# A change to a kernel

A Trainium2 kernel in raw Bass. Each change is traced through the code before it is run; then its result is given, and at the end why.

## The inputs

From the reference program:

~~~python
kernel_name = 'mk_xattn_ffn_d2_seqx_r8_266f6f'
~~~

The reference program's inputs, by name, type and shape:

~~~text
x: float32 [16, 56, 512]
ctx_4096: float32 [16, 1500, 512]
L0_xattn_conv_w: float32 [1, 2, 7]
L0_xattn_bn_gamma: float32 [1]
L0_xattn_bn_beta: float32 [1]
L0_ffn_router_w: float32 [512, 16]
L0_ffn_router_b: float32 [16]
L0_ffn_router_bias: float32 [16]
L0_ffn_ew1: float32 [16, 512, 128]
L0_ffn_eb1: float32 [16, 128]
L0_ffn_ew2: float32 [16, 512, 128]
L0_ffn_eb2: float32 [16, 128]
L0_ffn_ew3: float32 [16, 128, 512]
L0_ffn_eb3: float32 [16, 512]
L0_ffn_sw1: float32 [512, 256]
L0_ffn_sb1: float32 [256]
L0_ffn_sw2: float32 [512, 256]
L0_ffn_sb2: float32 [256]
L0_ffn_sw3: float32 [256, 512]
L0_ffn_sb3: float32 [512]
L1_xattn_Wq: float32 [512, 512]
L1_xattn_bq: float32 [512]
L1_xattn_Wk: float32 [512, 512]
L1_xattn_bk: float32 [512]
L1_ffn_W_base: float32 [512, 512]
L1_ffn_b_base: float32 [512]
L1_ffn_W_gate: float32 [8, 512]
L1_ffn_W_thr: float32 [512]
L1_ffn_b_thr: float32 [1]
L1_ffn_A_w: float32 [8, 16, 512]
L1_ffn_B_w: float32 [8, 512, 16]
~~~

## The kernel

This version passes the check below. Parts that the changes do not touch are left out, as marked.

~~~python
from contextlib import ExitStack
import concourse.bass as bass
from concourse import mybir
F32 = mybir.dt.float32
I32 = mybir.dt.int32
U32 = mybir.dt.uint32
BF16 = mybir.dt.bfloat16
ALU = mybir.AluOpType
ACT = mybir.ActivationFunctionType
AX = mybir.AxisListType
P = 128
BIG = 3.4028235e38
EPS = 1e-5
class Chain:
    def __init__(self, eng, sem, base=0):
        self.eng, self.sem, self.base, self.n = eng, sem, base, 0
    def step(self, ins):
        self.n += 1
        return ins.then_inc(self.sem, 1)
    def settle(self, upto=None):
        self.eng.wait_ge(self.sem, self.base + (self.n if upto is None else upto))
    def link(self, ins):
        self.step(ins)
        self.settle()
def bass_xattn_ffn_layers(nc, A, out):
    x_dram, ctx_dram = A["x"], A["ctx_4096"]
    B, C, D = x_dram.shape
    S = ctx_dram.shape[1]
    KD = D // P
    E, INTER = A["L0_ffn_ew1"].shape[0], A["L0_ffn_ew1"].shape[2]
    SP = 125
# ... lines 32 to 35 left out
    R = 64
    T = B // 2
    TOK = B * R
    NB = (2 * B * C - E) // P + E
    TOPK = 34
    NS = 40
    ES = E + 2
    GR = 4
# ... lines 44 to 46 left out
    with ctx:
        def sb(name, shape, dt=F32):
            return ctx.enter_context(nc.sbuf_tensor(name, shape, dt))
# ... lines 50 to 53 left out
        bank = [PS3[:, 0, :], PS3[:, 1, :], PS3[:, 2, :]] + [t[:, :] for t in PS]
        xnat = sb("xnat", [P, T, D])
        normed = sb("normed", [P, T, D])
        xnT = sb("xnT", [P, KD, TOK])
        spare = xnT[:, :, :].rearrange("p k n -> p (k n)")
        crucial = normed[:, :, :].rearrange("p t d -> p (t d)").rearrange("p (k n) -> p k n", k=KD)
# ... lines 60 to 63 left out
        wq = work[:, 0:2048].rearrange("p (k n) -> p k n", k=KD)
        wk = work[:, 2048:4096].rearrange("p (k n) -> p k n", k=KD)
# ... lines 66 to 83 left out
        hsh = sb("hsh", [P, 2048])
# ... lines 85 to 96 left out
        mq = sb("mq", [P, KD, D])
        wbT = sb("wbT", [P, KD, D])
        agT = sb("agT", [P, KD, P + 9])
        bT = sb("bT", [P, D])
# ... lines 101 to 112 stand in the diff
        okay = sb("okay", [P, KD], I32)
        thr_ns = [tail[:, 288 + 8 * n:296 + 8 * n].rearrange("p (a k) -> p a k", a=2) for n in range(2)]
        full = sb("full", [P, KD])
# ... lines 116 to 118 left out
        ident = sb("ident", [P, P])
        pathmean = sb("pathmean", [P, P])
        ones = sb("ones", [P, P])
# ... lines 122 to 142 left out
        cw_bc = sb("cw_bc", [P, 16])
        bthr_bc = sb("bthr_bc", [P, 1])
        cols12 = sb("cols12", [P, 12])
        b12 = sb("b12", [P, 2, ES])
        uv = sb("uv", [P, 2, KD])
# ... lines 148 to 154 stand in the diff
        bnmv = sb("bnmv", [P, T, 2])
        lnv = sb("lnv", [P, T])
        lns = sb("lns", [P, T])
        lnr = sb("lnr", [P, T])
        top = sb("top", [P, KD, NS])
        sel = [sb(f"sel{n}", [P, KD, C]) for n in range(2)]
        f1 = sb("f1", [P, KD, C])
        f2 = sb("f2", [P, KD, C])
# ... lines 163 to 170 stand in the diff
        so_far = top[:, :, :].rearrange("p k n -> p (k n)")[:, 0:T * E]
        place, second_gate = (a[:, :, :].rearrange("p k c -> p (k c)")[:, 0:T * E].rearrange("p (t e) -> p t e", t=T) for a in (f1, f2))
        gate = cand[:, :, :].rearrange("p k c -> p (k c)")[:, 0:T * ES].rearrange("p (t e) -> p t e", t=T)
# ... lines 174 to 179 left out
        ctxT = [late[:, SJ * D + s * KD * S:SJ * D + (s + 1) * KD * S].rearrange("p (k s) -> p k s", k=KD) for s in range(2)]
        gateT = work[0:E + 1, 0:TOK]
# ... lines 182 to 194 stand in the diff
            hwT_done hwT_evac fin_done fin_added stored last_var last_root last_ready last_turned last_xT_evac pre_dve pre_cc logits_exp stats_done dve_qb""".split()
# ... lines 196 to 205 left out
        def _(sp):
            sp.dma_start(ident[:, :], A["ident"]).then_inc(s["ident_loaded"], 16)
            def rows_load(dst, src, loaded):
                for rows in (slice(0, SPLIT), slice(SPLIT, SP)):
                    sp.dma_start(dst[rows], src[rows]).then_inc(loaded, 16)
# ... lines 211 to 213 left out
            for g in range(SG):
# ... lines 215 to 220 stand in the diff
                             x_dram.rearrange("(t j) c d -> j c t d", j=2)[j]).then_inc(s["x_loaded"], 16)
            ctx_load(1, 1)
            sp.dma_start(pathmean[:, :], A["pathmean"]).then_inc(s["const_loaded"], 16)
            sp.dma_start(lower[:, :], A["lower"]).then_inc(s["const_loaded"], 16)
# ... lines 225 to 232 stand in the diff
                            A["L1_ffn_B_w"][:, c * P:(c + 1) * P, :].rearrange("e p r -> p e r"))
            def small_weights():
                weights(rw[:, :, :], A["L0_ffn_router_w"].rearrange("(k p) n -> p k n", p=P))
                weights(eb3[0:E, :], A["L0_ffn_eb3"])
                weights(eb3[E:E + 1, :], row(A["L0_ffn_sb3"]))
# ... lines 238 to 246 stand in the diff
            def row_weights():
                load(rows12[0:4, :], A["L1_ffn_W_thr"].rearrange("(k p) -> k p", p=P))
# ... lines 249 to 267 left out
            sp.wait_ge(s["flag_ready"], 1)
            with sp.If(sp.value_load(flag[0:1, 0:1], min_val=0, max_val=1) > 0):
                for p in range(2):
                    rows_load(slot[p], ctx_dram[p].rearrange("(j p) d -> p j d", p=SP), fb_loaded[p])
                with sp.Fori(1, T) as i:
# ... lines 273 to 292 stand in the diff
            for n in range(NB):
                sp.wait_ge(s["yb_ready"], n + 1)
                sp.dma_start(ys[n * P:(n + 1) * P, :], yb[n % 4]).then_inc(yb_stored[n % 4], 16)
            sp.wait_ge(s["experts_done"], 1)
            sp.dma_start(base_bc, row(A["L1_ffn_b_base"]).broadcast_to([P, D])).then_inc(s["bias_loaded"], 16)
            def cslot_load(b, n, h):
                src = ctx_dram[b].rearrange("(p j) d -> p j d", p=SP)
# ... lines 300 to 308 left out
            with sp.Fori(0, T // 2 - 1) as i:
                for p in range(2):
                    for h in range(2):
                        sp.wait_ge(s[("o_half", "o_done")[h]], 2 * i + p + 1 + 2 * h)
                        for a in range(2):
                            cslot_load(4 * i + 2 * p + a + 4, 2 * p + a, h)
            for t in range(T):
                sp.wait_ge(s["fin_added"], t + 1)
                for j in range(2):
                    sp.dma_start(out[2 * t + j], xnat[R * j:R * j + C, t, :]).then_inc(s["stored"], 16)
            sp.wait_ge(s["stored"], 32 * T)
        @block.gpsimd
# ... lines 321 to 331 stand in the diff
                cols = bass.ds(b * R, C)
                pool.tensor_tensor(crucial[:, :, cols], sel[p][:, :, :], xnT[:, :, cols], ALU.mult).then_inc(s["pool_cr"], 1)
                pool.wait_ge(s["pool_cr"], b + 1)
                pool.sem_inc(s["pool_over"], 1)
                pool.tensor_tensor(xnT[:, :, cols], xnT[:, :, cols], crucial[:, :, cols], ALU.subtract).then_inc(s["pool_sel"], 1)
# ... lines 337 to 355 left out
            def base_bias(t):
                pool.wait_ge(s["last_ready"], t + 1)
                rows = xnat[:, bass.ds(t, 1), :]
# ... lines 359 to 370 left out
        def _(act):
            act.sem_inc(s["tp_evac"], 4)
# ... lines 373 to 380 stand in the diff
            def evac(b, p, m, order=ORDER):
                g = order[m]
                act.wait_ge(s["tp_done"], b * KD * SG + m + 1)
                act.activation(ctxT[p][:, g // SG, (g % SG) * GW:(g % SG + 1) * GW],
                               bank[m % 4][:, 0:GW], ACT.Copy).then_inc(s["tp_evac"], 1)
            def partial_copy(b, hp):
                act.wait_ge(s["sums_done"], b * HALVES + hp + 1)
                act.activation(partial[hp % 2], bank[4 + hp % 2][:, 0:2 * P], ACT.Copy).then_inc(s["partial_ready"], 1)
# ... lines 389 to 424 left out
            with act.If(act.value_load(flag[0:1, 0:1], min_val=0, max_val=1) > 0):
                act.sem_inc(s["fb_evac"], 4)
                with act.Fori(0, T) as i:
                    for p in range(2):
                        act.wait_ge(s["ctxT_free"], 2 * i + p + 1)
                        for g in range(KD * SG):
# ... lines 431 to 436 stand in the diff
            def pre_wait():
                n[0] += 1
                act.wait_ge(s["pre_done"], n[0])
                return bank[4 + (n[0] - 1) % 4]
            b = pre_wait()
# ... lines 442 to 448 stand in the diff
            b = pre_wait()
            pre(cols12[:, :], b[:, 0:12])
            pre(b12[:, 0, :], b[:, 16:16 + ES])
# ... lines 452 to 469 stand in the diff
                act.wait_ge(s["h_done"], n + 1)
# ... lines 471 to 495 left out
            for h in range(2):
# ... lines 497 to 503 stand in the diff
                    act.wait_ge(s["lnT_done"], 2 * T + t + 1)
                    act.activation(xnT[:, :, t * P:(t + 1) * P], bank[1 + t % 2].rearrange("p (k n) -> p k n", k=KD),
                                   ACT.Copy).then_inc(s["lnT_evac"], 1)
# ... lines 507 to 574 left out
        def _(pe):
            pe.sem_inc(s["o_done"], 2)
            pe.sem_inc(s["s_done"], 4)
            def mm(o, l, r, first, last):
                return pe.matmul(o, l, r, start=first, stop=last)
# ... lines 580 to 647 left out
            with pe.If(pe.value_load(flag[0:1, 0:1], min_val=0, max_val=1) > 0):
                with pe.Fori(0, T) as i:
                    for p in range(2):
                        pe.wait_ge(fb_loaded[p], (i + 1) * 32)
                        for g in range(KD * SG):
                            pe.wait_ge(s["fb_evac"], (2 * i + p) * KD * SG + g + 1)
                            for q in range(4):
# ... lines 655 to 660 stand in the diff
                if n[0] >= 4:
                    pe.wait_ge(s["pre_evac"], freed[n[0] % 4])
                build(bank[4 + n[0] % 4]).then_inc(s["pre_done"], 1)
                n[0] += 1
                job.total += evacs
                freed[(n[0] - 1) % 4] = job.total
# ... lines 667 to 688 left out
            def j_mq(x):
                def build(b):
                    for k in range(KD):
# ... lines 692 to 703 stand in the diff
            job(1, j_aw)
            job(1, j_bw)
            for k in range(KD):
# ... lines 707 to 734 stand in the diff
                    ins = mm(bank[0][:, t * E:(t + 1) * E], xnT[:, k, t * P:(t + 1) * P], rw[:, k, :], k == 0, k == KD - 1)
# ... lines 736 to 739 left out
            ins.then_inc(s["router_done"], 1)
# ... lines 741 to 749 left out
            def shared_out(t):
# ... lines 751 to 754 left out
                cols = slice((t % 4) * P, (t % 4 + 1) * P)
# ... lines 756 to 762 stand in the diff
            flat = lambda a: a.rearrange("p t e -> p (t e)")
            mm(bank[7][:, 0:T * E], tri, flat(picked), True, False)
            mm(bank[7][:, 0:T * E], ones[:, :], so_far, False, True)
            mm(bank[7][:, T * E:T * E + E], ones[:, :], counted[:, T - 1:T * E:T], True, True).then_inc(s["ranks_done"], 1)
# ... lines 767 to 896 left out
            def attention(pair, p, loads, first=False):
# ... lines 898 to 926 left out
                for j in range(SJ):
                    if j % 4 == 0:
                        pe.wait_ge(s["pt_evac"], pair * SG + j // 4 + 1)
                    for a in range(2):
                        rows = slice(R * a, R * a + R)
# ... lines 932 to 952 left out
        def _(dve):
            ln = Chain(dve, s["dve_ln"])
            def layernorm(stage, stats=True):
                if stats:
                    for t in range(T):
                        ln.step(dve.bn_stats(bnst[:, t, :], xnat[:, t, :]))
                    ln.settle()
                for t in range(T):
                    ln.step(dve.bn_aggr(bnmv[:, t, :], bnst[:, t, :]))
                ln.settle()
                dve.tensor_scalar(lnv[:, :], bnmv[:, :, 1], EPS, None, ALU.add).then_inc(s["ln_var"], 1)
                dve.wait_ge(s["ln_root"], stage + 1)
                ln.link(dve.reciprocal(lnr[:, :], lns[:, :]))
                for t in range(T):
                    dve.tensor_scalar(normed[:, t, :], xnat[:, t, :], bnmv[:, t, 0:1], lnr[:, t:t + 1],
                                      ALU.subtract, ALU.mult).then_inc(s["ln_ready"], 1)
            dve.sem_inc(s["ctxT_free"], 2)
            dve.wait_ge(s["ident_loaded"], 16)
            ini = Chain(dve, s["pre_dve"])
            dve.tensor_copy(identb[:, :], ident[:, :]).then_inc(s["bf_ready"], 1)
            dve.memset(onesb[:, :], 1.0).then_inc(s["bf_ready"], 1)
            for k in range(KD):
# ... lines 975 to 980 stand in the diff
                dve.sem_inc(s["wait_over"], 1)
# ... lines 982 to 1001 left out
                    dve.tensor_scalar(above[k][:, 0:S], ctxT[p][:, k, :], ladder[p][:, k, w:w + 1], None, ALU.is_gt).then_inc(s["cmp_done"], 1)
# ... lines 1003 to 1013 left out
            def search(b, p, first=False, last=False):
# ... lines 1015 to 1017 left out
                def step(n, h, between=None):
                    w = 4 >> n
                    ks = slice(2 * h, 2 * h + 2)
                    counts = bank[6 + h][:, 0:2]
                    dve.wait_ge(s["counts_done"], b * HALVES + 2 * n + h + 1)
                    ch.step(dve.tensor_scalar(okay[:, ks], counts, TOPK - 0.5, None, ALU.is_lt))
                    judged = ch.n
                    if pieces:
                        pieces.pop(0)()
                    if between:
                        between(ch, 1 - p, sorted_to[0])
                        sorted_to[0] = ch.n
                    ch.settle(judged)
                    over_wait()
                    ch.step(dve.copy_predicated(ladder[p][:, ks, 0:w], okay[:, ks].unsqueeze(2).broadcast_to([P, 2, w]),
                                                ladder[p][:, ks, w:2 * w]))
                    halved = ch.n
                    ch.step(dve.copy_predicated(thr_ns[p][:, 1, ks], okay[:, ks], counts))
                    ch.settle(halved)
# ... lines 1037 to 1091 left out
            dve.wait_ge(s["pool_sel"], B + 2)
            ini.link(dve.tensor_scalar(full[:, :], full[:, :], TOPK - 0.5, None, ALU.is_gt))
            ini.link(dve.scalar_tensor_tensor(out=full[:, :], in0=past_least[:, :], scalar=2.0 * TOPK - S - 0.5, in1=full[:, :],
                                              op0=ALU.is_lt, op1=ALU.add))
            ini.link(dve.tensor_reduce(fsum[:, :], full[:, :], AX.X, ALU.add))
# ... lines 1097 to 1102 stand in the diff
                fb0.link(dve.tensor_tensor(xnT[:, :, :], xnT[:, :, :], crucial, ALU.add))
                with dve.Fori(0, T) as i:
                    for p in range(2):
# ... lines 1106 to 1133 left out
                        ch.link(dve.tensor_tensor(sel[p][:, :, :], f1[:, :, :], f2[:, :, :], ALU.mult))
                        cols = bass.ds(b * R, C)
# ... lines 1136 to 1210 stand in the diff
            logits = bank[0][:, 0:T * E].rearrange("p (t e) -> p t e", t=T)
# ... lines 1212 to 1218 left out
            dve.sem_inc(s["gates_ready"], 1)
# ... lines 1220 to 1225 left out
            def ranks(v, n, low, res):
                q, q2 = (pair_tables[:, a, 0:T * n * n].rearrange("p (t a b) -> p t a b", t=T, a=n) for a in range(2))
                mine = v.unsqueeze(3).broadcast_to([P, T, n, n])
# ... lines 1229 to 1260 left out
            dve.sem_inc(s["gates_ready"], 1)
# ... lines 1262 to 1293 left out
            dve.sem_inc(s["slots_ready"], 1)
            dve.sem_inc(s["y_rows_ready"], 1)
# ... lines 1296 to 1302 stand in the diff
                                          block_no[0:1, lo:hi].unsqueeze(2).broadcast_to(shape), ALU.is_le))
                rt.link(dve.tensor_reduce(ended[:, lo:hi], past, AX.X, ALU.add))
            rt.link(dve.tensor_scalar(block_expert[:, :], ended, float(E - 1), None, ALU.min))
            dve.sem_inc(s["blocks_ready"], 1)
            dve.wait_ge(s["x_rows_done"], 1)
            dve.tensor_copy(x_row[:, :], bank[7][:, 256:256 + NB]).then_inc(s["x_rows_ready"], 1)
# ... lines 1309 to 1315 left out
            mine = second_gate
# ... lines 1317 to 1327 left out
            def block_product(n):
                dve.wait_ge(s["hb_silu"], n + 1)
                dve.tensor_tensor(hb[n % 3][:, 0:INTER], hb[n % 3][:, 0:INTER], hb[n % 3][:, INTER:], ALU.mult).then_inc(s["hb_ready"], 1)
            def block_y(n):
                dve.wait_ge(s["yb_done"], n + 1)
                if n >= 4:
# ... lines 1334 to 1339 stand in the diff
                if 0 <= n + 2 < NB:
# ... lines 1341 to 1346 left out
            def pair_norm(g):
                pair = slice(2 * g, 2 * g + 2)
                ln.settle()
                for t in (2 * g, 2 * g + 1):
# ... lines 1351 to 1357 stand in the diff
                                      ALU.subtract, ALU.mult).then_inc(s["ln_ready"], 1)
                for t in (2 * g, 2 * g + 1):
                    dve.wait_ge(s["ln_ready"], 2 * T + t + 1)
# ... lines 1361 to 1421 left out
            def tile_add(t):
                dve.wait_ge(s["pool_bias"], t + 1)
                dve.wait_ge(s["fin_done"], t + 1)
                rows = xnat[:, bass.ds(t, 1), :]
                dve.tensor_tensor(rows, rows, bank[7].unsqueeze(1), ALU.add).then_inc(s["fin_added"], 1)
            def attention(pair, last=False, first=False):
                at = Chain(dve, s["dve_at"], pair * 6)
# ... lines 1429 to 1474 left out
            for piece in (tile_norm, tile_logits, tile_weights, tile_products, tile_add):
# ... lines 1476 to 1482 stand in the diff
HALVES = 6
SEARCH_STEPS = SORT_STEPS + PICK_STEPS + HALVES * 3
FALLBACK_STEPS = 1 + 20 + 16 + 3 + 6 + 1 + 2
ORDER = [0, 3, 6, 9, 1, 2, 4, 5, 7, 8, 10, 11]
# ... lines 1487 to 1493 stand in the diff
        'L0_ffn_sw1', 'L0_ffn_sb1', 'L0_ffn_sw2', 'L0_ffn_sb2', 'L0_ffn_sw3', 'L0_ffn_sb3', 'L1_xattn_Wq', 'L1_xattn_bq',
        'L1_xattn_Wk', 'L1_xattn_bk', 'L1_ffn_W_base', 'L1_ffn_b_base', 'L1_ffn_W_gate', 'L1_ffn_W_thr', 'L1_ffn_b_thr',
        'L1_ffn_A_w', 'L1_ffn_B_w']
# ... lines 1497 to 1503 stand in the diff
    reset = np.ones((4, 56), np.float32)
# ... lines 1505 to 1509 left out
    route = np.concatenate([(p[:, None] < p[None, :]).astype(np.float32), np.tile(fresh.reshape(-1), (128, 1)),
                            np.tile(128.0 * np.arange(7), (128, 1)), np.tile(128.0 * np.arange(blocks), (128, 1)),
                            real[:, None], np.where(real, 0, blocks * 128 + 128)[:, None], np.tile(np.arange(128), (128, 1)),
# ... lines 1513 to 1519 stand in the diff
    import numpy as _np
# ... lines 1521 to 1524 left out
    arrays, A = {}, {}
    given = {n: inputs[n] for n in _INS}
    given.update(_constants())
    for name, v in given.items():
        a = _np.ascontiguousarray(v)
        arrays[f"in_{name}_dram"] = a
        A[name] = nc.dram_tensor(f"in_{name}_dram", a.shape, _mybir.dt.from_np(a.dtype), kind="ExternalInput").ap()
# ... lines 1532 to 1535 left out
~~~

## The check

Each version is built for the chip and then run in the instruction-level simulator with its race detector on. The run must end, and the outputs must be finite and agree with the reference within bounds. A version can fail by a data race, a semaphore race, a deadlock, NaN or inf, wrong values, a read of memory that it has not written, or a refusal by the build. The simulator fills memory that was never written with NaN and refuses most reads of bytes that still belong to an earlier tile.

## Change 1, to the kernel above

~~~diff
--- before.py
+++ after.py
@@ -101,12 +101,14 @@
         SPAD = SJ * P
         above = [t[:, :, :].rearrange("p k n -> p (k n)")[:, SPAD // 2 * n:SPAD // 2 * (n + 1)].bitcast(BF16)
                  for t in (mq, wbT) for n in range(2)]
+        uv_rows = hsh[:, 1024:1024 + D]
         partial = [mq[:, :, :].rearrange("p k n -> p (k n)")[:, SPAD + P * n:SPAD + P * (n + 1)].bitcast(BF16) for n in range(2)]
         identb = sb("identb", [P, P], BF16)
         onesb = sb("onesb", [P, 2], BF16)
         tail = wbT[:, :, :].rearrange("p k n -> p (k n)")[:, SPAD:]
         cand = sb("cand", [P, KD, C])
         ladder = [sb("ladder", [P, KD, 16]), tail[:, KD * C:KD * C + KD * 16].rearrange("p (k n) -> p k n", k=KD)]
+        shifted = cand[:, :, :].rearrange("p k c -> p (k c)")[:, 0:P + 12]
         edge = [tail[:, 304 + 4 * n:308 + 4 * n] for n in range(2)]
         past_edge = [tail[:, 312 + 4 * n:316 + 4 * n] for n in range(2)]
         past_least = sb("past_least", [P, KD])
@@ -148,7 +150,7 @@
         bqk = sb("bqk", [P, KD + 2])
         qbk = sb("qbk", [P, T])
         st = sb("st", [P, 2, KD, 2, B])
-        cpad = sb("cpad", [P, 2, P + 6])
+        band = sb("band", [P, 2, P + 35])
         zc = sb("zc", [P, P])
         attA = sb("attA", [P, P])
         bnst = sb("bnst", [P, T, 6])
@@ -163,8 +165,7 @@
         s1 = sb("s1", [P, KD])
         sm = sb("sm", [P, 8])
         lg, lg2 = (t[:, :, :].rearrange("p k c -> p (k c)")[:, 0:T * E].rearrange("p (t e) -> p t e", t=T) for t in sel)
-        tv = sb("tv", [P, T, 4])
-        gm = sb("gm", [P, T, GR])
+        tv, gm = (zc[:, 32 * n:32 * n + 32].rearrange("p (t a) -> p t a", t=T) for n in range(2))
         pair_tables = tabs[:, 0:2 * T * E].rearrange("p (a n) -> p a n", a=2)
         counted = tabs[:, T * E:2 * T * E]
         picked = tabs[:, 4 * T * E:5 * T * E].rearrange("p (t e) -> p t e", t=T)
@@ -182,13 +183,13 @@
         q_part = work[:, 3072:3072 + D]
         xn = nc.dram_tensor("xn_rows", (TOK, D), F32, kind="Internal").ap()
         ys = nc.dram_tensor("ys_rows", (NB * P, D), F32, kind="Internal").ap()
-        names = """bf_ready ident_loaded edge_ready past_done searched rows_loaded sums_done partial_ready counts_done cmp_done dve_s pool_sel
+        names = """bf_ready ident_loaded edge_ready past_done fb_finished conv_loaded conv_bands gated b12_loaded rows_loaded sums_done partial_ready counts_done cmp_done dve_s pool_sel
             sel_ready flag_ready fb_tp_done fb_evac dve_fb dve_red pool_cr pool_over full_ready fsum_done
             fb_done wait_over act_over zeroed bias_loaded x_loaded const_loaded w_loaded tp_done tp_evac
             xn_stored ew_loaded sh_loaded picked_ready ranks_done slots_ready x_rows_done x_rows_ready y_rows_ready blocks_ready tx_done
             xbT_ready hb_done hb_summed hb_silu hb_ready hbT_done hbT_ready yb_done yb_ready combined
             ctxT_free ln_var ln_root ln_ready lnT_done lnT_evac pre_done pre_evac conv_in bn_a bn_b bn_c
-            sig_in sig_out attT delta_ready delta_done delta_added router_done gates_ready gateT_done
+            sig_in sig_out delta_ready delta_done delta_added router_done gates_ready gateT_done
             gateT_evac y_added h_done silu_done hT_ready y_done dve_ln dve_conv dve_rt dve_at dve_fin
             pool_bias experts_done o_half q_done q_evac q_ring qbk_done qbk_ready ft_done ft_act ft_dve
             s_done neg_bias exp_done pt_done pt_evac o_done o_added gl_done gl_copied exp9 w_ready hw_ready
@@ -215,6 +216,12 @@
                 j = slice(4 * g, 4 * g + 4)
                 rows_load(slot[0][:, j], first[:, j], first_loaded[g])
             sp.sem_inc(ctx_loaded[0], 32)
+            def row(a):
+                return a.rearrange("(a n) -> a n", a=1)
+            for dst, src in ((cw_bc[:, 0:14], A["L0_xattn_conv_w"].rearrange("a c k -> a (c k)").broadcast_to([P, 14])),
+                             (cw_bc[:, 14:15], row(A["L0_xattn_bn_gamma"]).broadcast_to([P, 1])),
+                             (cw_bc[:, 15:16], row(A["L0_xattn_bn_beta"]).broadcast_to([P, 1]))):
+                sp.dma_start(dst, src).then_inc(s["conv_loaded"], 16)
             sp.wait_ge(s["zeroed"], 1)
             for j in range(2):
                 sp.dma_start(xnat[R * j:R * j + C, :, :],
@@ -225,8 +232,6 @@
             sp.dma_start(reset[:, :], A["reset"]).then_inc(s["const_loaded"], 16)
             def weights(dst, src):
                 sp.dma_start(dst, src).then_inc(s["w_loaded"], 16)
-            def row(a):
-                return a.rearrange("(a n) -> a n", a=1)
             def lora_b():
                 for c in range(KD):
                     weights(bw[:, c, :].rearrange("p (e r) -> p e r", e=E1),
@@ -238,9 +243,6 @@
                 weights(route[:, :], A["route"])
                 weights(rb_bc[:, 0, :], row(A["L0_ffn_router_b"]).broadcast_to([P, E]))
                 weights(rb_bc[:, 1, :], row(A["L0_ffn_router_bias"]).broadcast_to([P, E]))
-                weights(cw_bc[:, 0:14], A["L0_xattn_conv_w"].rearrange("a c k -> a (c k)").broadcast_to([P, 14]))
-                weights(cw_bc[:, 14:15], row(A["L0_xattn_bn_gamma"]).broadcast_to([P, 1]))
-                weights(cw_bc[:, 15:16], row(A["L0_xattn_bn_beta"]).broadcast_to([P, 1]))
                 weights(bthr_bc[:, :], row(A["L1_ffn_b_thr"]).broadcast_to([P, 1]))
             def load(dst, src):
                 sp.dma_start(dst, src).then_inc(s["rows_loaded"], 16)
@@ -273,20 +275,20 @@
                     for p in range(2):
                         sp.wait_ge(s["fb_tp_done"], (2 * i + p - 1) * KD * SG)
                         rows_load(slot[p], ctx_dram[2 * i + p].rearrange("(j p) d -> p j d", p=SP), fb_loaded[p])
-            sp.wait_ge(s["searched"], 1)
+                sp.wait_ge(s["fb_finished"], 1)
             for e in range(E):
                 w12 = ew[:, e, 0:1024].rearrange("p (k m n) -> p k m n", k=KD, m=2)
                 for m in range(2):
                     sp.dma_start(w12[:, :, m], A[f"L0_ffn_ew{m + 1}"][e].rearrange("(k p) n -> p k n", p=P)).then_inc(s["ew_loaded"], 16)
                 sp.dma_start(ew[:, e, 1024:1536], A["L0_ffn_ew3"][e]).then_inc(s["ew_loaded"], 16)
-            sp.wait_ge(s["pre_evac"], PRE_ACT)
+            sp.wait_ge(s["pre_evac"], PRE_ACT - 2)
             for m in range(2):
                 sp.dma_start(sw12[:, :, m * 256:(m + 1) * 256],
                              A[f"L0_ffn_sw{m + 1}"].rearrange("(k p) n -> p k n", p=P)).then_inc(s["sh_loaded"], 16)
             sp.dma_start(sw3, A["L0_ffn_sw3"].rearrange("(h p) n -> p h n", p=P)).then_inc(s["sh_loaded"], 16)
             for m in range(2):
                 sp.dma_start(b12_bc[:, :, m * INTER:(m + 1) * INTER],
-                             A[f"L0_ffn_eb{m + 1}"].unsqueeze(0).broadcast_to([P, E, INTER])).then_inc(s["sh_loaded"], 16)
+                             A[f"L0_ffn_eb{m + 1}"].unsqueeze(0).broadcast_to([P, E, INTER])).then_inc(s["b12_loaded"], 16)
             for t in range(T):
                 sp.wait_ge(s["ln_ready"], T + t + 1)
                 sp.dma_start(xn[t * P:(t + 1) * P, :], normed[:, t, :]).then_inc(s["xn_stored"], 16)
@@ -321,11 +323,12 @@
         def _(pool):
             pool.memset(xnat[:, :, :], 0.0).then_inc(s["zeroed"], 1)
             pool.memset(ones[:, :], 1.0).then_inc(s["zeroed"], 1)
-            pool.memset(cpad[:, :, :], 0.0).then_inc(s["zeroed"], 1)
+            pool.memset(shifted, 0.0).then_inc(s["zeroed"], 1)
+            pool.memset(band[:, :, :], 0.0).then_inc(s["zeroed"], 1)
             pool.wait_ge(s["lnT_evac"], T)
             pool.memset(crucial, 0.0).then_inc(s["zeroed"], 1)
             pool.sem_inc(s["pool_sel"], 2)
-            pool.wait_ge(s["zeroed"], 4)
+            pool.wait_ge(s["zeroed"], 5)
             def split(b, p):
                 pool.wait_ge(s["sel_ready"], b + 1)
                 pool.sem_inc(s["pool_over"], 1)
@@ -373,8 +376,8 @@
             def ln_root(stage):
                 act.wait_ge(s["ln_var"], stage + 1)
                 act.activation(lns[:, :], lnv[:, :], ACT.Sqrt).then_inc(s["ln_root"], 1)
-            def ln_evac(stage):
-                for t in range(T):
+            def ln_evac(stage, tiles=range(T)):
+                for t in tiles:
                     act.wait_ge(s["lnT_done"], stage * T + t + 1)
                     act.activation(xnT[:, :, t * P:(t + 1) * P],
                                    bank[4 + t % 4].rearrange("p (k n) -> p k n", k=KD), ACT.Copy).then_inc(s["lnT_evac"], 1)
@@ -431,6 +434,7 @@
                             act.wait_ge(s["fb_tp_done"], (2 * i + p) * KD * SG + g + 1)
                             act.activation(ctxT[p][:, g // SG, (g % SG) * GW:(g % SG + 1) * GW],
                                            bank[g % 4][:, 0:GW], ACT.Copy).then_inc(s["fb_evac"], 1)
+                act.wait_ge(s["fb_finished"], 1)
             n = [0]
             def pre(dst, src):
                 act.activation(dst, src, ACT.Copy).then_inc(s["pre_evac"], 1)
@@ -442,7 +446,6 @@
             pre(agT[:, :, 0:P], b.rearrange("p (k n) -> p k n", k=KD))
             b = pre_wait()
             pre(bT[:, :], b)
-            act.wait_ge(s["searched"], 1)
             for k in range(KD):
                 b = pre_wait()
                 pre(wbT[:, k, :], b)
@@ -452,18 +455,36 @@
             pre(b12[:, 1, :], b[:, 48:48 + ES])
             pre(agT[:, :, P:P + E1], b[:, 80:80 + KD * E1].rearrange("p (k n) -> p k n", k=KD))
             pre(agT[:, :, P + E1], b[:, 0:4])
-            for k in range(KD):
+            for k in range(2):
                 b = pre_wait()
                 pre(mq[:, k, :], b)
             act.wait_ge(s["bn_c"], 1)
-            act.activation(sm[:, 4:5], sm[:, 3:4], ACT.Sqrt).then_inc(s["sig_out"], 1)
+            act.activation(sm[:, 6:8], sm[:, 4:6], ACT.Sqrt).then_inc(s["sig_out"], 1)
             act.wait_ge(s["sig_in"], 1)
-            act.activation(zc[:, :], zc[:, :], ACT.Sigmoid).then_inc(s["sig_out"], 1)
+            act.activation(attA[:, :], zc[:, :], ACT.Sigmoid).then_inc(s["sig_out"], 1)
+            act.wait_ge(s["sig_out"], 2)
+            def gated(h):
+                for k in range(2):
+                    for b in range(8 * h, 8 * h + 8):
+                        rows = xnT[:, k, b * R:(b + 1) * R]
+                        gate = (KD + k) * B + b
+                        act.activation(rows, rows, ACT.Copy, scale=attA[:, gate:gate + 1]).then_inc(s["gated"], 1)
+            gated(0)
+            gated(1)
+            for k in range(2, KD):
+                b = pre_wait()
+                pre(mq[:, k, :], b)
+            b = pre_wait()
+            for m in range(2):
+                pre(uv_rows[R * m:R * m + 1, :], b[R * m:R * m + 1, :])
             b = pre_wait()
             pre(uv[:, :, :], b[:, 0:8].rearrange("p (m k) -> p m k", m=2))
             pre(bqk[:, 5:6], b[:, 8:9])
-            ln_root(1)
-            ln_evac(1)
+            for h in range(2):
+                mine = slice(4 * h, 4 * h + 4)
+                act.wait_ge(s["ln_var"], 2 + h)
+                act.activation(lns[:, mine], lnv[:, mine], ACT.Sqrt).then_inc(s["ln_root"], 1)
+                ln_evac(1, range(4 * h, 4 * h + 4))
             act.wait_ge(s["gates_ready"], 1)
             act.activation(lg2[:, :, :], lg[:, :, :], ACT.Exp).then_inc(s["logits_exp"], 1)
             def shared_silu(n):
@@ -497,7 +518,7 @@
                 act.wait_ge(s["gateT_done"], h + 1)
                 act.activation(gateT[:, 512 * h:512 * (h + 1)], bank[5 + h][0:E + 1, :], ACT.Copy).then_inc(s["gateT_evac"], 1)
             def pair_root(g):
-                act.wait_ge(s["ln_var"], 2 + g + 1)
+                act.wait_ge(s["ln_var"], 3 + g + 1)
                 act.activation(lns[:, 2 * g:2 * g + 2], lnv[:, 2 * g:2 * g + 2], ACT.Sqrt).then_inc(s["ln_root"], 1)
             def pair_xT(g):
                 for t in (2 * g, 2 * g + 1):
@@ -655,6 +676,7 @@
                                 ins = pe.transpose(bank[g % 4][:, q * SP:(q + 1) * SP],
                                                    slot[p][0:SP, 4 * (g % SG) + q, (g // SG) * P:(g // SG + 1) * P], ident[0:SP, 0:SP])
                             ins.then_inc(s["fb_tp_done"], 1)
+                pe.wait_ge(s["fb_finished"], 1)
             n = [0]
             freed = [0, 0, 0, 0]
             def job(evacs, build):
@@ -692,12 +714,17 @@
                         ins = mm(b, wq[:, k, x * P:(x + 1) * P], wk[:, k, :], k == 0, k == KD - 1)
                     return ins
                 return build
+            def j_uv_rows(b):
+                for k in range(KD):
+                    for m, (w, at) in enumerate(((wq, 4), (wk, 8))):
+                        ins = mm(b[R * m:R * m + 1, :], cols12[:, at + k:at + k + 1], w[:, k, :], k == 0, k == KD - 1)
+                return ins
             def j_uv(b):
-                for m, (w, at) in enumerate(((wq, 4), (wk, 8))):
+                pe.wait_ge(s["pre_evac"], PRE_ACT - 2)
+                for m in range(2):
                     for x in range(KD):
-                        for k in range(KD):
-                            mm(b[:, 4 * m + x:4 * m + x + 1], w[:, k, x * P:(x + 1) * P], cols12[:, at + k:at + k + 1],
-                               k == 0, k == KD - 1)
+                        mm(b[:, 4 * m + x:4 * m + x + 1], uv_rows[R * m:R * m + 1, x * P:(x + 1) * P],
+                           ones[R * m:R * m + 1, 0:1], True, True)
                 pe.wait_ge(s["pre_cc"], 1)
                 return mm(b[:, 8:9], ones[:, :], bqk[:, 4:5], True, True)
             pe.wait_ge(s["w_loaded"], W_LOADS * 16)
@@ -707,28 +734,38 @@
                 job(1, j_wb(k))
             pe.wait_ge(s["rows_loaded"], ROW_LOADS * 16)
             job(5, j_rows)
-            for k in range(KD):
+            for k in range(2):
                 job(1, j_mq(k))
-            pe.wait_ge(s["pre_evac"], PRE_ACT - 2)
             pe.wait_ge(s["conv_in"], 1)
+            pe.wait_ge(s["conv_bands"], 1)
+            flat4 = lambda a: a.rearrange("p k a b -> p (k a b)")
+            def along(ch):
+                return mm(bank[0][:, 0:P], band[:, ch, 32:32 + P], flat4(st[:, ch]), ch == 0, ch == 1)
+            along(0)
             for ch in range(2):
-                ins = pe.transpose(bank[4][:, ch * P:(ch + 1) * P], st[:, ch].rearrange("p k a b -> p (k a b)"), ident[:, :])
+                mm(bank[0][0:3, 32:P], band[:, ch, 32 + P:35 + P], flat4(st[:, ch, 0:KD - 1]), False, False)
+                mm(bank[0][P - 32:P, 0:P - 32], band[:, ch, 0:32], flat4(st[:, ch, 1:KD]), False, False)
+            ins = along(1)
             ins.then_inc(s["bn_a"], 1)
             pe.wait_ge(s["bn_b"], 1)
-            mm(bank[5][:, 0:1], pathmean[:, :], sm[:, 0:1], True, True).then_inc(s["bn_a"], 1)
+            mm(bank[1][:, 0:2], pathmean[:, :], bnmv[:, 0:2, 0], True, True).then_inc(s["bn_a"], 1)
             pe.wait_ge(s["bn_b"], 2)
-            mm(bank[5][:, 1:2], pathmean[:, :], sm[:, 2:3], True, True).then_inc(s["bn_a"], 1)
-            pe.wait_ge(s["sig_out"], 2)
-            pe.transpose(bank[6][:, 0:P], zc[:, :], ident[:, :]).then_inc(s["attT"], 1)
+            mm(bank[1][:, 2:4], pathmean[:, :], sm[:, 0:2], True, True).then_inc(s["bn_a"], 1)
+            for k in range(2, KD):
+                job(1, j_mq(k))
+            def delta_turn(h):
+                pe.wait_ge(s["delta_ready"], h + 1)
+                for t in range(4 * h, 4 * h + 4):
+                    if t >= 4:
+                        pe.wait_ge(s["delta_added"], t - 3)
+                    for k in range(KD):
+                        ins = pe.transpose(bank[t % 4][:, k * P:(k + 1) * P], xnT[:, k, t * P:(t + 1) * P], ident[:, :])
+                    ins.then_inc(s["delta_done"], 1)
+            delta_turn(0)
+            job(2, j_uv_rows)
+            delta_turn(1)
             job(2, j_uv)
             assert job.total == PRE_ACT
-            pe.wait_ge(s["delta_ready"], 1)
-            for t in range(T):
-                if t >= 4:
-                    pe.wait_ge(s["delta_added"], t - 3)
-                for k in range(KD):
-                    ins = pe.transpose(bank[t % 4][:, k * P:(k + 1) * P], xnT[:, k, t * P:(t + 1) * P], ident[:, :])
-                ins.then_inc(s["delta_done"], 1)
             def router(t):
                 pe.wait_ge(s["lnT_evac"], T + t + 1)
                 for k in range(KD):
@@ -756,7 +793,7 @@
                 for h in range(2):
                     mm(o, h_shared[2 * (t // 4) + h][:, cols], sw3[:, h, :], h == 0, False)
                 mm(o, gateT[:, t * P:(t + 1) * P], eb3[:, :], False, True).then_inc(s["y_done"], 1)
-            pe.wait_ge(s["sh_loaded"], 5 * 16)
+            pe.wait_ge(s["sh_loaded"], 3 * 16)
             pe.wait_ge(s["lnT_evac"], 2 * T)
             shared_hidden(0)
             pe.wait_ge(s["picked_ready"], 1)
@@ -975,6 +1012,16 @@
                 dve.memset(above[k][:, S:], 0.0).then_inc(s["bf_ready"], 1)
             ini.link(dve.memset(full[:, :], 0.0))
             ini.link(dve.memset(past_least[:, :], 0.0))
+            dve.wait_ge(s["zeroed"], 4)
+            dve.wait_ge(s["conv_loaded"], 48)
+            ini.link(dve.tensor_copy(shifted[:, 6:6 + P], ident[:, :]))
+            for ch in range(2):
+                rows = band[:, ch, 29:]
+                ini.link(dve.tensor_scalar(rows, shifted[:, 0:P + 6], cw_bc[:, 7 * ch:7 * ch + 1], None, ALU.mult))
+                for n in range(1, 7):
+                    ini.link(dve.scalar_tensor_tensor(out=rows, in0=shifted[:, n:n + P + 6], scalar=cw_bc[:, 7 * ch + n:7 * ch + n + 1],
+                                                      in1=rows, op0=ALU.mult, op1=ALU.add))
+            dve.sem_inc(s["conv_bands"], 1)
             def bc(ap, n):
                 return ap.unsqueeze(2).broadcast_to([P, KD, n])
             def over_wait():
@@ -1097,6 +1144,17 @@
             dve.sem_inc(s["full_ready"], 1)
             dve.wait_ge(s["fsum_done"], 1)
             dve.tensor_scalar(flag[:, :], bank[4][0:1, 0:1], 0.5, None, ALU.is_gt).then_inc(s["flag_ready"], 1)
+            def path_sums(rd):
+                for path, a in ((0, crucial), (1, xnT)):
+                    for k in range(KD):
+                        v = a[:, k, :].rearrange("p (b c) -> p b c", b=B)[:, :, 0:C]
+                        for what, op in ((0, ALU.max), (1, ALU.add)):
+                            rd.step(dve.tensor_reduce(st[:, what, k, path, :], v, AX.X, op))
+                rd.settle()
+                rd.step(dve.tensor_scalar(st[:, 1, :, 0, :], st[:, 1, :, 0, :], 1.0 / C, float(C / TOPK), ALU.mult, ALU.mult))
+                rd.link(dve.tensor_scalar(st[:, 1, :, 1, :], st[:, 1, :, 1, :], 1.0 / C, float(C / (C - TOPK)), ALU.mult, ALU.mult))
+            path_sums(Chain(dve, s["dve_red"]))
+            dve.sem_inc(s["conv_in"], 1)
             dve.wait_ge(s["flag_ready"], 1)
             with dve.If(dve.value_load(flag[0:1, 0:1], min_val=0, max_val=1) > 0):
                 fb0 = Chain(dve, s["fb_done"])
@@ -1136,75 +1194,82 @@
                         ch.link(dve.tensor_tensor(crucial[:, :, cols], sel[p][:, :, :], xnT[:, :, cols], ALU.mult))
                         ch.link(dve.tensor_tensor(xnT[:, :, cols], xnT[:, :, cols], crucial[:, :, cols], ALU.subtract))
                         assert ch.n == FALLBACK_STEPS, ch.n
-            dve.sem_inc(s["searched"], 1)
-            rd = Chain(dve, s["dve_red"])
-            for path, a in ((0, crucial), (1, xnT)):
-                for k in range(KD):
-                    v = a[:, k, :].rearrange("p (b c) -> p b c", b=B)[:, :, 0:C]
-                    for what, op in ((0, ALU.max), (1, ALU.add)):
-                        rd.step(dve.tensor_reduce(st[:, what, k, path, :], v, AX.X, op))
-            rd.settle()
-            dve.wait_ge(s["pre_evac"], 7)
-            rd.link(dve.tensor_tensor(bqk[:, 0:KD], cols12[:, 4:8], cols12[:, 8:12], ALU.mult))
-            dve.tensor_reduce(bqk[:, 4:5], bqk[:, 0:KD], AX.X, ALU.add).then_inc(s["pre_cc"], 1)
+                path_sums(Chain(dve, s["dve_red"], 18))
+                dve.sem_inc(s["fb_finished"], 1)
             cv = Chain(dve, s["dve_conv"])
-            cv.step(dve.tensor_scalar(st[:, 1, :, 0, :], st[:, 1, :, 0, :], 1.0 / C, float(C / TOPK), ALU.mult, ALU.mult))
-            cv.link(dve.tensor_scalar(st[:, 1, :, 1, :], st[:, 1, :, 1, :], 1.0 / C, float(C / (C - TOPK)), ALU.mult, ALU.mult))
-            dve.sem_inc(s["conv_in"], 1)
             dve.wait_ge(s["bn_a"], 1)
-            turned = bank[4][:, 0:2 * P].rearrange("p (c n) -> p c n", c=2)
-            cv.step(dve.tensor_copy(cpad[:, :, 3:3 + P], turned))
-            for q in range(KD):
-                here = slice(32 * q, 32 * q + 32)
-                if q > 0:
-                    cv.step(dve.tensor_copy(cpad[here, :, 0:3], turned[32 * q - 32:32 * q, :, P - 3:P]))
-                if q < KD - 1:
-                    cv.step(dve.tensor_copy(cpad[here, :, P + 3:P + 6], turned[32 * q + 32:32 * q + 64, :, 0:3]))
+            cv.link(dve.tensor_copy(zc[:, :].rearrange("p (a k b) -> p k a b", a=2, k=KD),
+                                    bank[0][:, 0:P].rearrange("p (k a b) -> p k a b", a=2, k=KD)))
+            for path in range(2):
+                cv.step(dve.bn_stats(bnst[:, path, :], zc[:, 64 * path:64 * path + 64]))
             cv.settle()
-            dve.wait_ge(s["w_loaded"], W_LOADS * 16)
-            for n in range(14):
-                win = cpad[:, n // 7, n % 7:n % 7 + P]
-                if n == 0:
-                    cv.link(dve.tensor_scalar(zc[:, :], win, cw_bc[:, 0:1], None, ALU.mult))
-                else:
-                    cv.link(dve.scalar_tensor_tensor(out=zc[:, :], in0=win, scalar=cw_bc[:, n:n + 1], in1=zc[:, :],
-                                                     op0=ALU.mult, op1=ALU.add))
-            cv.link(dve.bn_stats(bnst[:, 0, :], zc[:, :]))
-            cv.link(dve.bn_aggr(sm[:, 0:2], bnst[:, 0, :]))
+            for path in range(2):
+                cv.step(dve.bn_aggr(bnmv[:, path, :], bnst[:, path, :]))
+            cv.settle()
             dve.sem_inc(s["bn_b"], 1)
             dve.wait_ge(s["bn_a"], 2)
-            cv.link(dve.tensor_tensor(sm[:, 2:3], sm[:, 0:1], bank[5][:, 0:1], ALU.subtract))
-            cv.step(dve.tensor_copy(sm[:, 6:7], bank[5][:, 0:1]))
-            cv.link(dve.tensor_tensor(sm[:, 2:3], sm[:, 2:3], sm[:, 2:3], ALU.mult))
-            cv.link(dve.tensor_tensor(sm[:, 2:3], sm[:, 2:3], sm[:, 1:2], ALU.add))
+            cv.link(dve.tensor_tensor(sm[:, 0:2], bnmv[:, 0:2, 0], bank[1][:, 0:2], ALU.subtract))
+            cv.step(dve.tensor_copy(sm[:, 2:4], bank[1][:, 0:2]))
+            cv.link(dve.tensor_tensor(sm[:, 0:2], sm[:, 0:2], sm[:, 0:2], ALU.mult))
+            cv.link(dve.tensor_tensor(sm[:, 0:2], sm[:, 0:2], bnmv[:, 0:2, 1], ALU.add))
             dve.sem_inc(s["bn_b"], 1)
             dve.wait_ge(s["bn_a"], 3)
-            cv.link(dve.tensor_scalar(sm[:, 3:4], bank[5][:, 1:2], EPS, None, ALU.add))
+            cv.link(dve.tensor_scalar(sm[:, 4:6], bank[1][:, 2:4], EPS, None, ALU.add))
             dve.sem_inc(s["bn_c"], 1)
             dve.wait_ge(s["sig_out"], 1)
-            cv.link(dve.reciprocal(sm[:, 5:6], sm[:, 4:5]))
-            cv.link(dve.tensor_scalar(zc[:, :], zc[:, :], sm[:, 6:7], sm[:, 5:6], ALU.subtract, ALU.mult))
+            cv.link(dve.reciprocal(sm[:, 4:6], sm[:, 6:8]))
+            for path in range(2):
+                rows = zc[:, 64 * path:64 * path + 64]
+                cv.step(dve.tensor_scalar(rows, rows, sm[:, 2 + path:3 + path], sm[:, 4 + path:5 + path], ALU.subtract, ALU.mult))
+            cv.settle()
             cv.link(dve.tensor_scalar(zc[:, :], zc[:, :], cw_bc[:, 14:15], cw_bc[:, 15:16], ALU.mult, ALU.add))
             cv.link(dve.tensor_scalar(zc[:, :], zc[:, :], 0.0, None, ALU.max))
             dve.sem_inc(s["sig_in"], 1)
-            dve.wait_ge(s["attT"], 1)
-            cv.link(dve.tensor_copy(attA[:, :], bank[6][:, 0:P]))
-            def gates_of(k, path):
-                return attA[:, (2 * k + path) * B:(2 * k + path + 1) * B].unsqueeze(2).broadcast_to([P, B, R])
-            for k in range(KD):
-                for path, a in ((1, xnT), (0, crucial)):
-                    v = a[:, k, :].rearrange("p (b c) -> p b c", b=B)
-                    cv.step(dve.tensor_tensor(v, v, gates_of(k, path), ALU.mult))
-            cv.settle()
-            for k in range(KD):
-                cv.step(dve.tensor_tensor(xnT[:, k, :], xnT[:, k, :], crucial[:, k, :], ALU.add))
-            cv.settle()
-            dve.sem_inc(s["delta_ready"], 1)
-            for t in range(T):
-                dve.wait_ge(s["delta_done"], t + 1)
-                dve.tensor_tensor(xnat[:, t, :], xnat[:, t, :], bank[t % 4], ALU.add).then_inc(s["delta_added"], 1)
-            dve.wait_ge(s["delta_added"], T)
-            layernorm(1)
+            dve.wait_ge(s["pre_evac"], 7)
+            cv.link(dve.tensor_tensor(bqk[:, 0:KD], cols12[:, 4:8], cols12[:, 8:12], ALU.mult))
+            dve.tensor_reduce(bqk[:, 4:5], bqk[:, 0:KD], AX.X, ALU.add).then_inc(s["pre_cc"], 1)
+            dve.wait_ge(s["w_loaded"], W_LOADS * 16)
+            dve.wait_ge(s["sig_out"], 2)
+            def gates_of(k, path, h):
+                at = (path * KD + k) * B + 8 * h
+                return attA[:, at:at + 8].unsqueeze(2).broadcast_to([P, 8, R])
+            for h in range(2):
+                mine = slice(512 * h, 512 * h + 512)
+                for path, a, ks in ((0, crucial, range(KD)), (1, xnT, (2, 3))):
+                    for k in ks:
+                        v = a[:, k, mine].rearrange("p (b c) -> p b c", b=8)
+                        cv.step(dve.tensor_tensor(v, v, gates_of(k, path, h), ALU.mult))
+                cv.settle()
+                dve.wait_ge(s["gated"], 16 * (h + 1))
+                cv.link(dve.tensor_tensor(xnT[:, :, mine], xnT[:, :, mine], crucial[:, :, mine], ALU.add))
+                dve.sem_inc(s["delta_ready"], 1)
+            def delta_add(h):
+                for t in range(4 * h, 4 * h + 4):
+                    dve.wait_ge(s["delta_done"], t + 1)
+                    dve.tensor_tensor(xnat[:, t, :], xnat[:, t, :], bank[t % 4], ALU.add).then_inc(s["delta_added"], 1)
+            def half_stats(h):
+                for t in range(4 * h, 4 * h + 4):
+                    dve.wait_ge(s["delta_added"], t + 1)
+                    ln.step(dve.bn_stats(bnst[:, t, :], xnat[:, t, :]))
+                ln.settle()
+                for t in range(4 * h, 4 * h + 4):
+                    ln.step(dve.bn_aggr(bnmv[:, t, :], bnst[:, t, :]))
+                ln.settle()
+                mine = slice(4 * h, 4 * h + 4)
+                dve.tensor_scalar(lnv[:, mine], bnmv[:, mine, 1], EPS, None, ALU.add).then_inc(s["ln_var"], 1)
+            def half_norm(h):
+                mine = slice(4 * h, 4 * h + 4)
+                dve.wait_ge(s["ln_root"], 2 + h)
+                ln.link(dve.reciprocal(lnr[:, mine], lns[:, mine]))
+                for t in range(4 * h, 4 * h + 4):
+                    dve.tensor_scalar(normed[:, t, :], xnat[:, t, :], bnmv[:, t, 0:1], lnr[:, t:t + 1],
+                                      ALU.subtract, ALU.mult).then_inc(s["ln_ready"], 1)
+            delta_add(0)
+            half_stats(0)
+            delta_add(1)
+            half_norm(0)
+            half_stats(1)
+            half_norm(1)
             rt = Chain(dve, s["dve_rt"])
             dve.wait_ge(s["router_done"], 1)
             rt.step(dve.memset(gate[:, :, 0:ES:ES - 1], 1.0))
@@ -1296,7 +1361,7 @@
             ended = tabs[0:1, 256:256 + NB]
             half = (NB + 1) // 2
             for lo, hi, room in ((0, half, st[:, :, :, :, :].rearrange("p c k a b -> p (c k a b)")),
-                                 (half, NB, cpad[:, :, :].rearrange("p a n -> p (a n)"))):
+                                 (half, NB, band[:, :, :].rearrange("p a n -> p (a n)"))):
                 past = room[0:1, 0:(hi - lo) * E].rearrange("p (n e) -> p n e", e=E)
                 shape = [1, hi - lo, E]
                 rt.link(dve.tensor_tensor(past, to_end[0:1].unsqueeze(1).broadcast_to(shape),
@@ -1334,6 +1399,7 @@
                     dve.wait_ge(yb_stored[n % 4], 16 * (n // 4))
                 dve.tensor_copy(yb[n % 4], bank[3 + n % 2]).then_inc(s["yb_ready"], 1)
             experts = []
+            dve.wait_ge(s["b12_loaded"], 32)
             for n in range(-3, NB):
                 if 0 <= n + 2 < NB:
                     experts.append(dve.value_load(block_expert[0:1, n + 2:n + 3], min_val=0, max_val=E - 1))
@@ -1351,7 +1417,7 @@
                     ln.step(dve.bn_aggr(bnmv[:, t, :], bnst[:, t, :]))
                 ln.settle()
                 dve.tensor_scalar(lnv[:, pair], bnmv[:, pair, 1], EPS, None, ALU.add).then_inc(s["ln_var"], 1)
-                dve.wait_ge(s["ln_root"], 2 + g + 1)
+                dve.wait_ge(s["ln_root"], 3 + g + 1)
                 ln.link(dve.reciprocal(lnr[:, pair], lns[:, pair]))
                 for t in (2 * g, 2 * g + 1):
                     dve.tensor_scalar(normed[:, t, :], xnat[:, t, :], bnmv[:, t, 0:1], lnr[:, t:t + 1],
@@ -1476,7 +1542,7 @@
                 piece(T - 1)
 SH_BANK = (1, 3, 5, 1)
 OUT_BANK = (3, 4, 0)
-PRE_ACT = 5 + 1 + 1 + 4 + 4 + 2
+PRE_ACT = 5 + 1 + 1 + 4 + 4 + 2 + 2
 TILE_STEPS = 2 + 3 + 5 + 6
 SORT_STEPS = 2 + 4 + 2 + 1
 PICK_STEPS = 2
@@ -1487,7 +1553,7 @@
 FIRST_ORDER = [0, 3, 6, 9, 1, 4, 7, 10, 2, 5, 8, 11]
 FIRST_NEXT = [[], [], [], [], [0, 1, 2, 3, 4, 5], [6, 7, 8, 9, 10, 11]]
 PAST = [[0], [1], [], [2], [3], []]
-W_LOADS = 4 + 4 + 1 + 1 + 2 + 3 + 1 + 2
+W_LOADS = 4 + 4 + 1 + 1 + 2 + 1 + 2
 ROW_LOADS = 3 + 1 + 6
 _INS = ['x', 'ctx_4096', 'L0_xattn_conv_w', 'L0_xattn_bn_gamma', 'L0_xattn_bn_beta', 'L0_ffn_router_w', 'L0_ffn_router_b',
         'L0_ffn_router_bias', 'L0_ffn_ew1', 'L0_ffn_eb1', 'L0_ffn_ew2', 'L0_ffn_eb2', 'L0_ffn_ew3', 'L0_ffn_eb3',
@@ -1497,7 +1563,6 @@
 def _constants():
     import numpy as np
     p = np.arange(128)
-    path = (p // 16) % 2
     first = np.ones((8, 16), np.float32)
     first[:, 0] = 0.0
     low = [np.tril(np.ones((4, 4), np.float32), -1).reshape(-1), first.reshape(-1)]
@@ -1513,7 +1578,7 @@
                             np.tile(128 * np.arange(8), (128, 2)) + p[:, None]], 1).astype(np.float32)
     return {"route": route,
             "ident": np.eye(128, dtype=np.float32),
-            "pathmean": (path[:, None] == path[None, :]).astype(np.float32) / 64,
+            "pathmean": np.full((128, 128), 1.0 / 128, np.float32),
             "lower": np.tile(np.concatenate(low), (128, 1)),
             "reset": np.tile(reset.reshape(-1), (128, 1))}
 def kernel(**inputs):
~~~

### Trace

1. The diff, hunk by hunk.
- `uv_rows` is `hsh[:, 1024:1536]`; `shifted` is the first 140 columns of `cand`.
- `cpad` becomes `band` [P, 2, 163]; `tv` and `gm` move into `zc[:, 0:64]`.
- Semaphores: `fb_finished`, `conv_loaded`, `conv_bands`, `gated`, `b12_loaded` are new; `attT` and `searched` go.
- SP: three `cw_bc` loads move early; the waits on `searched` and `PRE_ACT` change; `b12_bc` gets its own semaphore.
- Pool: one more memset, and `zeroed` is awaited at 5.
- ACT: Sqrt, Sigmoid, 32 `gated` activations, `uv_rows` evacuations, `ln_root` in halves.
- PE: convolution by band matmuls in bank 0, means in bank 1, `j_uv_rows`, `delta_turn` halves.
- DVE: band building, `path_sums` before and inside the fallback, batch norm per path, gates and layer norm in halves.
- Constants: `PRE_ACT` 19, `W_LOADS` less 3, `pathmean` 1/128.

2. Start-up. Pool increments `zeroed` for `xnat`, `ones`, `shifted`, `band`, then `crucial` after `lnT_evac`. DVE waits for 4, so `shifted` and `band` are zeroed and no cycle through the fifth arises. Pool's own wait at 5 counts all five. The three `cw_bc` loads give 48, and DVE waits for 48. `row` is now defined above its first use. `W_LOADS` loses exactly these three.

3. Band indices. `shifted` has a 1 at column 6+p. The slice `n:n+134` ends at 140 for n=6, its width; `band[:, ch, 29:]` is 134 wide. Tap n lands at band column p+35-n. From column 32, output j is p+3-n, so n = p-j+3: the old window `x[j+n-3]`. Columns 0:32 are j = -32..-1, which belong to partitions 96..127 of the chunk before; the line reads chunks 1..3 into columns 0:96. Columns 160:163 are j = 128..130, partitions 0..2 of the next chunk; the line reads chunks 0..2 into columns 32:128. Both edges are right, and columns 0:29 are memset zeros.

4. Does PSUM accumulate across these partial outputs? `along(0)` starts the group over all 128 partitions and 128 columns. The Trainium skill's PSUM page says a matmul without the first flag adds where the bit is set. The four spill products and `along(1)` come later, without start, on columns already marked. The sum is right. Only the last increments `bn_a`, and matmuls complete in program order by the TensorE page.

5. Are banks 0 and 1 free? Their earlier contents feed the search through ACT's evacuation, and `conv_in` follows the search. In the fallback PE also waits for `fb_finished`. The two `bank[1]` groups use columns 0:2 and 2:4; the second waits for `bn_b` 2, set after DVE's settled reads of 0:2.

6. Fallback. `path_sums` has 16 reductions and 2 scalings, 18 steps, so base 18 fits the second call. `conv_in` is already 1 then, but PE passes `fb_finished` inside its If before reading `st`. SP and ACT do likewise. Without fallback, `flag_ready` follows the search, so ACT's write of `wbT` over `above` and `tail` has no printed reader left. The printed waits on `searched` are all removed.

7. Batch norm. `zc` is stored as (a, k, b), path 0 in columns 0:64. Per-partition mean and variance over 64 values are averaged over 128 partitions by a matrix of 1/128, covering all values of a path. Variance adds the squared mean difference. `sm` uses 0:2, 2:4, 4:6, 6:8 of its 8 columns. The reciprocal overwrites 4:6 only after ACT's Sqrt signalled `sig_out`. `tv` and `gm` overwrite `zc` in routing, after DVE waited for `sig_out` 2, when Sigmoid had read it.

8. Gates. Partitions of `attA` are features, and column `(path*KD+k)*B+b` matches `zc`. ACT scales `xnT` chunks 0 and 1; DVE scales chunks 2, 3 and `crucial`: each piece once. ACT waits for its own `sig_out` 2 before reading `attA`. Each half makes 2*8 = 16 increments, and DVE waits for 16, then 32, before the sum. A [P,1] scale operand is legal by the ScalarE page.

9. Jobs. Jobs 0,1 are aw, bw; 2..5 wb; 6 rows; 7,8 mq0,1; 9,10 mq2,3; 11 uv_rows; 12 uv. Totals are 2, 6, 11, 13, 15, 17, 19 = `PRE_ACT`. ACT takes them in this order, so the banks agree: uv_rows in 7, uv in 4. `j_uv` waits for 17, when both rows are evacuated. SP's wait at 17 releases `wq` and `wk`, whose last readers are the uv_rows products.
`j_uv_rows` interleaves two groups in one bank at partitions 0 and 64; the PSUM page makes zero regions per quadrant, so neither start clears the other.

10. `j_uv` takes K=1 operands at partitions 0 and 64 and writes one bank, in adjacent columns. Is this a bank conflict? The PSUM page warns that different row tiles must not write one bank at once, with software responsible. Four one-column products come from partition 0, then four from partition 64, with no wait between. This is a real chip hazard if the switch overlaps. Both are on one in-order queue, and to different bytes; whether the simulator checks overlap inside TensorE the code does not show. It stays the main risk.

11. Deadlock through the halves. DVE raises both `delta_ready` before `delta_add(0)`. PE turns tiles 0..3, does uv_rows, then tile 4 waits for `delta_added` 1, which DVE gives before `half_stats(0)`. PE then reaches uv; `pre_cc` was set before the gates, after `pre_evac` 7, which is `cols12`. ACT evacuates uv, meets `ln_var` 2 and gives `ln_root` 2. DVE has passed `delta_add(1)` and runs `half_norm(0)`. `ln_evac` for tiles 0..3 needs only these `ln_ready` values. DVE goes on to `half_stats(1)`, `ln_var` 3, `ln_root` 3. Pair waits shift from 2 to 3, matching one extra increment. No cycle.

12. Overwrites. `normed` shares bytes with `crucial`, but both sums finish before `half_norm(0)`. ACT overwrites `xnT` tiles after PE's delta transposes, since uv follows them on PE. Bank 4 now holds uv when the next LN transposes begin there; they wait for `ln_ready` 9, which needs `ln_root` 2, given by ACT after its in-order uv evacuation.

13. Rest. `sh_loaded` has three loads and PE waits for 48; `b12_loaded` has two and DVE waits for 32 before the expert loop. `hsh` also backs storage in unprinted lines; the later SiLU writes come after ACT's own uv evacuation, and earlier tenants are unprinted. `band` as scratch is larger than `cpad`, with its PE reads long over. SBUF shrinks slightly: 58 floats more, 64 fewer.

14. Forecast: the counts, indices and orders close. The riskiest new access is `uv_rows` inside `hsh`, closed by `pe.wait_ge(s["pre_evac"], PRE_ACT - 2)` for the printed accesses; the row-tile change in `j_uv` is the residual doubt. A pass is expected.

Verdict before the run: it passes the check (chance of passing: 79 in 100).

### Result

The version failed with a data race.

~~~text
PsumBankConflict: PSUM bank conflict (core 0): PE WRITE(bank4) and the earlier PE WRITE(bank4) both use PSUM bank 1, partitions 0-31, and nothing orders them: the earlier instruction is PE instruction #3396 and engine PE is only synchronized with PE instructions through #3376. PSUM collision: two Tensor Engine matmuls from different row tiles (stationary operands at SBUF partitions 0 and 64, tiling mode 32x128) write the same PSUM bank quadrant (partitions 0-127 and 0-127) without ordering. The PE array runs different row tiles of one tiling mode concurrently; on trn2 this is NRT error 1004 (PSUM_COLLISION) at 4 or more fp32 columns per matmul and silently wrong sums at 1-2 columns.
Prior Instruction I-3338 :  PE Matmult out=[dt.float32@bank4_set+3:[[512, 128], [1, 1]]] in=[dt.float32@ones_set:[[128, 1], [1, 1]], dt.float32@hsh_set+1408:[[2048, 1], [1, 128]]] start_tensor_calc=True stop_tensor_calc=True tile_size=(32, 128) tile_position=(0, 0) 
Current Instruction I-3339 :  PE Matmult out=[dt.float32@bank4_set+4:[[512, 128], [1, 1]]] in=[dt.float32@ones_set+8192:[[128, 1], [1, 1]], dt.float32@hsh_set+132096:[[2048, 1], [1, 128]]] start_tensor_calc=True stop_tensor_calc=True tile_size=(32, 128) tile_position=(64, 0) 
~~~

## Trying a fix

Step 10 found this: the message's I-3338 (`bank4_set+3`, partition 0) and I-3339 (`bank4_set+4`, partition 64) are its two row tiles in `j_uv`. The repair can order `m` = 1 behind completion of `m` = 0; a wait on its last product keeps the layout. No other printed bank mixes such row tiles.

~~~diff
--- before.py
+++ after.py
@@ -190,5 +190,5 @@
             xbT_ready hb_done hb_summed hb_silu hb_ready hbT_done hbT_ready yb_done yb_ready combined
             ctxT_free ln_var ln_root ln_ready lnT_done lnT_evac pre_done pre_evac conv_in bn_a bn_b bn_c
-            sig_in sig_out delta_ready delta_done delta_added router_done gates_ready gateT_done
+            sig_in sig_out uv_turned delta_ready delta_done delta_added router_done gates_ready gateT_done
             gateT_evac y_added h_done silu_done hT_ready y_done dve_ln dve_conv dve_rt dve_at dve_fin
             pool_bias experts_done o_half q_done q_evac q_ring qbk_done qbk_ready ft_done ft_act ft_dve
@@ -724,6 +724,8 @@
                 for m in range(2):
                     for x in range(KD):
-                        mm(b[:, 4 * m + x:4 * m + x + 1], uv_rows[R * m:R * m + 1, x * P:(x + 1) * P],
-                           ones[R * m:R * m + 1, 0:1], True, True)
+                        ins = mm(b[:, 4 * m + x:4 * m + x + 1], uv_rows[R * m:R * m + 1, x * P:(x + 1) * P],
+                                 ones[R * m:R * m + 1, 0:1], True, True)
+                    ins.then_inc(s["uv_turned"], 1)
+                    pe.wait_ge(s["uv_turned"], m + 1)
                 pe.wait_ge(s["pre_cc"], 1)
                 return mm(b[:, 8:9], ones[:, :], bqk[:, 4:5], True, True)
~~~

Matmuls complete in program order, so each wait on `uv_turned` covers all four products before it. The partition 64 tile then starts after the partition 0 tile has landed, and the `ones` product follows both. The waits name earlier increments of the same queue, so no cycle arises, and `PRE_ACT` is unchanged. One more semaphore is a small risk; a later fault in the gates, the layer norm halves or the unprinted tenants of `hsh` is the larger one. Chance of passing: 80 in 100.

The patched version passed the check.

The run confirms that the wait on `uv_turned` between the two row tiles clears the reported conflict; the patched version was not run on a chip. The patch cures the fault and keeps the row-wise `uv_rows` products. The second wait, before the `ones` product, was not tested alone, so its need is not proven. Another mend would give the `m` = 1 products a bank and an evacuation of their own.

## Why change 1 failed

The Trainium skill's PSUM page decides the case: different row tiles may not write one bank at the same time, and software has to order them. Before the change, the products of `j_uv` contracted `w[:, k, ...]` with a column of `cols12` over all 128 partitions, so no two partial row tiles met in the bank.

A chip would be harmed too: the page records silently wrong sums at one or two columns per matmul, and these are one column wide.

The trace in hindsight. Step 10 went wrong in its weighing. It kept the pair as the main risk, but set against it: "Both are on one in-order queue, and to different bytes". Neither protects. The Trainium skill's TensorE page shows matmuls on different row tiles running concurrently, about 4 ns apart in start, and its PSUM page says that a different address in the same bank and quadrant still collides.

The step also doubted whether the simulator looks inside TensorE. The message shows that it does. `R * m` with R = 64, a one-row contraction, one `b` for both m and no wait were all printed, so the finding was available.

Step 14 then claimed that "the counts, indices and orders close" and named the `PRE_ACT - 2` wait as the closing line for `uv_rows`. That wait orders the evacuation before the reads; it does nothing between the two groups of products. The patched version leaves it in place and adds the missing order inside `j_uv`. The job totals of step 9 stand: they follow from the printed `job` calls, and the build passed `assert job.total == PRE_ACT`, which checks the last of them.

To carry over. When a change makes short-contraction matmuls take operands from different start partitions, such as 0 and 64, check whether they write the same PSUM bank quadrant without a wait; issue order on TensorE and disjoint columns do not make that safe.
